# A change to a kernel

A Trainium2 kernel in raw Bass. Each change is traced through the code before it is run; then its result is given, and at the end why.

## The inputs

From the reference program:

~~~python
kernel_name = 'mk_cond_resid_d2_seqx_r2_c152d2'
~~~

The reference program's inputs, by name, type and shape:

~~~text
x: float32 [4, 1024, 1024]
fside_BxSx1_0: float32 [4, 1024, 1]
cond_2048: float32 [4, 1024]
L1_cond_W_emb: float32 [1024, 2048]
L1_cond_b_emb: float32 [2048]
L1_cond_g_norm: float32 [1024]
L1_cond_W_qkv: float32 [1024, 3072]
L1_cond_g_q: float32 [64]
L1_cond_g_k: float32 [64]
L1_cond_W_out: float32 [1024, 1024]
~~~

## The kernel

This version passes the check below. Parts that the changes do not touch are left out, as marked.

~~~python
from contextlib import ExitStack
import concourse.bass as bass
from concourse import mybir
F32 = mybir.dt.float32
F32R = mybir.dt.float32r
BF16 = mybir.dt.bfloat16
I32 = mybir.dt.int32
U8 = mybir.dt.uint8
ALU = mybir.AluOpType
ACT = mybir.ActivationFunctionType
AX = mybir.AxisListType.X
P = 128
LOWEST = -3.4028234663852886e38
SIGN = -2147483648
def wait(e, sem, value):
    if not isinstance(value, int) or value > 0:
        e.wait_ge(sem, value)
def wait_apart(e, sem, value, passed):
    e.wait_ge(sem, value)
    if not isinstance(value, int):
        e.sem_inc(passed, 1)
def cond_block(nc, x, s_in, cond, w_emb, b_emb, g_norm, w_qkv, g_q, g_k, w_out, out, ctx):
    B, N, D = x.shape
    T = N // P
    KT = D // P
    DH = g_q.shape[0]
    HEADS = D // DH
    PAIRS = HEADS // 2
# ... lines 29 to 32 left out
    EPS = 1e-6
    HALF = N // 2
# ... lines 35 to 37 left out
    def sem(name):
        return ctx.enter_context(nc.semaphore(name))
    def sb(name, shape, dt=F32):
        return ctx.enter_context(nc.sbuf_tensor(name, shape, dt))
# ... lines 42 to 44 left out
    sq = sb("sq", [P, 4, DH])
    qkn = sb("qkn", [P, 2, 6, DH])
# ... lines 47 to 58 left out
    small = {n: sb(n, [P, w]) for n, w in dict(
        ss=8, rs=8, half4=4, rl=T, kmx=T, knm=T, kz=T, krz=T, kw=T, cnt=8, tot4=4, tot=1, neq=1, reach=1,
        pre=1, r0=1, rank=1, carry=1, ssx=T, rsx=T).items()}
    ss, rs, half4, rl = (small[n] for n in ("ss", "rs", "half4", "rl"))
# ... lines 63 to 78 left out
    vh = inner.enter_context(nc.sbuf_tensor("vh", [P, 2, T, 2, DH + 1], F32R))
    vl = inner.enter_context(nc.sbuf_tensor("vl", [P, 2, T, 2, DH + 1], F32R))
# ... lines 81 to 88 left out
    inner.enter_context(nc.sbuf_tensor("below_wf", [P, N], F32))
    wf = inner.enter_context(nc.sbuf_tensor("wf", [P, KT, 3, P], F32))
    vhf = inner.enter_context(nc.sbuf_tensor("vhf", [P, 2, T, 2, DH + 1], F32))
    inner.enter_context(nc.sbuf_tensor("below_wo", [P, 2 * T * 2 * (DH + 1)], F32))
# ... lines 93 to 97 left out
    inner.enter_context(nc.sbuf_tensor("below_xtmp", [P, N], F32))
# ... lines 99 to 102 left out
    inner.enter_context(nc.sbuf_tensor("below_xlo", [P, KT * N + 3 * N], F32))
    xlo = inner.enter_context(nc.sbuf_tensor("xlo", [P, 6, HALF], F32R))
    inner.enter_context(nc.sbuf_tensor("below_xlo2", [P, 2 * N], F32))
# ... lines 106 to 118 left out
        return x67[:, t - 6, :] if t >= 6 else xin[side(b)][:, t % 2, :]
    def low_at(k):
        return xlo[:, k, :] if k < 6 else xlo2[:, k - 6, :]
    def full_at(k):
        return xtmp[:, k, :] if k < 6 else pf[:, 2, (k - 6) * HALF:(k - 5) * HALF]
    def tri(b):
        return scn[side(b)][:, 3 * P:4 * P]
    params = spare[0:NC + 24, 0:P]
    gqk = spare[:, 2 * P:3 * P].rearrange("p (a d) -> p a d", a=2)
    w_full, w_high, w_low = (a[:].rearrange("p k s c -> p (k s c)") for a in (wf, wh, wl))
    tb = otok[:].rearrange("p t c -> p (t c)")
    mask = xr[1][:].rearrange("p a n -> p (a n)").bitcast(BF16)
    ones = stage[:].rearrange("p a n -> p (a n)").bitcast(BF16)[:, 0:HALF]
    mask_cuts = [0, 3072, 5632, 7168, T * N]
    cond_rows = pf[0:B, 0:2, :]
    xres, yout = pf[:, 0, :], pf[:, 1, :]
    pst = ctx.enter_context(nc.psum_tensor("pst", [P, 4, HALF], F32))
    ppv = ctx.enter_context(nc.psum_tensor("ppv", [P, 2, HALF], F32))
    pax = ctx.enter_context(nc.psum_tensor("pax", [P, 2, HALF], F32))
    paxr = pax[:].bitcast(F32R)
    d_par, d_wemb, d_gqk, d_s, d_tb, d_w, d_wo = (
        sem(n) for n in ("d_par", "d_wemb", "d_gqk", "d_s", "d_tb", "d_w", "d_wo"))
    d_key = [sem(f"d_key{t}") for t in range(T)]
    d_xin = [sem(f"d_xin{t}") for t in range(2)]
    d_x67 = [sem(f"d_x67{t}") for t in range(2)]
    d_x1 = [sem(f"d_x1{t}") for t in range(2)]
    d_res = [sem(f"d_res{t}") for t in range(2)]
    d_y = [sem(f"d_y{t}") for t in range(2)]
    c_pool, c_cst, c_par, c_parT, c_cnd, c_rows, c_cndT = (
        sem(n) for n in ("c_pool", "c_cst", "c_par", "c_parT", "c_cnd", "c_rows", "c_cndT"))
    k_max, k_key, k_exp, k_diag = sem("k_max"), sem("k_key"), sem("k_exp"), sem("k_diag")
    passed = sem("passed")
    y_mask, y_sum, y_up = sem("y_mask"), sem("y_sum"), sem("y_up")
    z_init, z_cnt, z_sum, z_tot, z_up = (sem(n) for n in ("z_init", "z_cnt", "z_sum", "z_tot", "z_up"))
    f_dve, f_tri, f_x1, f_sq, f_rs, f_xr, f_xt, f_ev = (
        sem(n) for n in ("f_dve", "f_tri", "f_x1", "f_sq", "f_rs", "f_xr", "f_xt", "f_ev"))
# ... lines 155 to 160 stand in the diff
    o_wi, o_mm, o_add = sem("o_wi"), sem("o_mm"), sem("o_add")
    d_ost, d_oe = sem("d_ost"), sem("d_oe")
    d_oin = [sem(f"d_oin{t}") for t in range(2)]
    w_h, w_l, f_lo, c_one, a_vs = (sem(n) for n in ("w_h", "w_l", "f_lo", "c_one", "a_vs"))
    d_wst, d_w2, d_wos, c_tri = sem("d_wst"), sem("d_w2"), sem("d_wos"), sem("c_tri")
    d_xst = sem("d_xst")
    d_xl = [sem(f"d_xl{r}") for r in range(2)]
    oT_scr = nc.dram_tensor("oT_scr", [D, N], F32, kind="Internal").ap()
    xl_scr = nc.dram_tensor("xl_scr", [T, P, KT * P], F32, kind="Internal").ap()
    xl_parts = xl_scr.rearrange("t p (k c) -> p t k c", k=KT)
    w_scr = nc.dram_tensor("w_scr", [PAIRS, P, 2, KT * 3 * P], F32, kind="Internal").ap()
    wo_scr = nc.dram_tensor("wo_scr", [P, KT, N], F32, kind="Internal").ap()
    oT_pairs = oT_scr.rearrange("(i p) n -> p i n", p=P)
    x_v = x.rearrange("b (p t) n -> b p t n", t=T)
    out_v = out.rearrange("b (p t) n -> b p t n", t=T)
    wqkv_v = w_qkv.rearrange("(k p) (s i c) -> p k s i c", p=P, s=3, i=PAIRS)
    def qkv_bank(alone, t):
        return ppv[:, 0, :] if alone and t % 2 else pax[:, 0, :]
    def row_banks(hh, alone=False):
        return pst[:, 2:4, :] if hh else pax if alone else pst[:, 0:2, :]
    def evicted(hh):
        return heads_t if hh else ostg
    def max_banks(alone, j):
        return ppv if alone and (j + j // T) % 2 else pax
    early = xhf[:, 0:KT - 1, HALF:N]
    def late(b, t):
        at = heads_t[:] if t % 2 else vhf[:, b % 2].rearrange("p t h d -> p (t h d)")
        return at[:, 0:(KT - 1) * P].rearrange("p (k c) -> p k c", c=P)
    def heads_of(b, k, t):
        if k == KT - 1:
            return ostg[:, t * P:(t + 1) * P]
        return early[:, k, t * P:(t + 1) * P] if t < 4 else late(b, t)[:, k, :]
    CST = 2
    class Sync:
        def __init__(self, e):
            self.e = e
# ... lines 197 to 222 left out
        def full_w(self, n):
            wait(self.e, d_wst, 32 * n)
# ... lines 225 to 260 left out
        def boundary(self, ob, fb, kb):
# ... lines 262 to 274 left out
            for t in range(T):
# ... lines 276 to 282 left out
                if fb is not None and t == 0:
                    wait(e, c_cnd, int(ob is None))
# ... lines 285 to 325 left out
        def pair(self, b, i, par, search, prep, first):
            e, gp = self.e, PAIRS * b + i
            if first:
# ... lines 329 to 331 left out
            if prep:
                for t in range(2):
                    self.load_xl(gp + 1, t)
            if not first:
# ... lines 336 to 339 left out
            if prep:
                for t in range(2, T):
                    self.load_xl(gp + 1, t)
                wait_apart(e, a_qkv, T * (gp + 2), passed)
# ... lines 344 to 360 left out
    class Pool:
        def __init__(self, e):
            self.e = e
        def setup(self):
# ... lines 365 to 375 left out
            e.memset(vh[:].bitcast(F32).rearrange("p a t h d -> p (a t h) d")[:, :, DH:DH + 1], 1.0).then_inc(c_one, 1)
            e.memset(vl[:].bitcast(F32).rearrange("p a t h d -> p (a t h) d")[:, :, DH:DH + 1], 0.0).then_inc(c_one, 1)
            e.sem_inc(t_lo, CST)
            e.wait_ge(d_gqk, 32)
            e.tensor_tensor(gain_qk[:], gqk[:, 0, :], gqk[:, 1, :], ALU.mult).then_inc(a_g, 1)
# ... lines 381 to 386 left out
            for k in range(KT):
                cols = slice(k * P, (k + 1) * P)
                w = e.tensor_tensor(wo[0][:, k, cols], wo[0][:, k, cols], ident, ALU.add)
            w.then_inc(o_wi, 1)
        def split_w(self, n, c):
            e, cols = self.e, slice(c * N, (c + 1) * N)
            e.wait_ge(w_h, 3 * n + c + 1)
            e.tensor_tensor(w_low[:, cols], w_full[:, cols], w_high[:, cols].bitcast(F32),
                            ALU.subtract).then_inc(w_l, 1)
        def low(self, gp, hh, kt):
            e, w = self.e, T * (2 * gp + hh) + kt
            e.wait_ge(t_ex, CST + w + 1)
            e.tensor_tensor(pl[:, w % 3, :], pf[:, w % 3, :], ph[:, w % 3, :].bitcast(F32),
                            ALU.subtract).then_inc(t_lo, 1)
        def keys_tile(self, b, t):
            e, k = self.e, T * b + t
            wait_apart(e, k_key, 3 * k + 3, passed)
            e.affine_select(out=keys[:, t, :], in_=keys[:, t, :], compare_op=ALU.not_equal, fill=LOWEST,
                            base=t, pattern=[[-1, N]], channel_multiplier=T).then_inc(k_diag, 1)
            wait_apart(e, k_diag, k + 1, passed)
        def search_alone(self, b):
            pass
        def feature_scale(self, b, t):
            e, n = self.e, T * b + t
            e.wait_ge(f_sq, n + 1)
            e.tensor_scalar(rsx[:, t:t + 1], ssx[:, t:t + 1], 1.0 / D, EPS, ALU.mult, ALU.add).then_inc(f_rs, 1)
            e.wait_ge(f_rs, 2 * n + 1)
            e.tensor_tensor(rsx[:, t:t + 1], rsx[:, t:t + 1], half4[:, 0:1], ALU.pow).then_inc(f_rs, 1)
        def feature_low(self, b, g, k):
            e, cols = self.e, slice(g * HALF, (g + 1) * HALF)
            e.wait_ge(f_ev, 2 * KT * b + KT * g + k + 1)
            e.tensor_tensor(low_at(k), full_at(k), xh[:, k, cols].bitcast(F32), ALU.subtract).then_inc(f_lo, 1)
        def boundary(self, ob, fb, kb):
# ... lines 420 to 427 left out
                e.affine_select(out=tri(fb), in_=tri(fb), compare_op=ALU.is_gt, fill=0.0, base=0,
                                pattern=[[1, P]], channel_multiplier=-1).then_inc(c_tri, 1)
            for t in range(4):
                self.feature_scale(fb, t)
            for k in range(KT):
                self.feature_low(fb, 0, k)
                if k == 3:
                    self.feature_scale(fb, 4)
            self.feature_scale(fb, 5)
            self.prep_tile(gp, 0, fb % 2)
            self.feature_scale(fb, 6)
            self.prep_tile(gp, 1, fb % 2)
            self.feature_scale(fb, 7)
            self.prep_scale(gp, 2)
            for k in range(2):
                self.feature_low(fb, 1, k)
            self.prep_scale(gp, 3)
            for k in range(2, KT):
                self.feature_low(fb, 1, k)
            self.prep_parts(gp, 2, fb % 2)
            self.prep_parts(gp, 3, fb % 2)
            for t in range(4, T):
                self.prep_tile(gp, t, fb % 2)
            if kb is not None:
                for t in range(T):
                    self.keys_tile(kb, t)
            if fb == 0:
                for c in range(3):
                    self.split_w(1, c)
        def minus_row(self, b, par):
            e = self.e
            e.wait_ge(a_row, 2 * b + 1)
            e.memset(sA[par][DH:DH + 1, 2:4, :].bitcast(F32), -1.0).then_inc(a_row, 1)
            e.wait_ge(a_row, 2 * b + 2)
        def zero_row(self, gp, par):
# ... lines 463 to 502 stand in the diff
                    e.wait_ge(o_mm, 2 * T * b)
                    ones_col = vh[:].bitcast(F32).rearrange("p a t h d -> p a (t h) d")[:, 1 - par, :, DH:DH + 1]
                    e.memset(ones_col, 1.0).then_inc(c_one, 1)
                    e.wait_ge(c_one, b + 2)
                else:
                    e.wait_ge(w_l, 6)
                self.minus_row(b, 1 - par)
            if prep:
                e.wait_ge(t_pv, CST + 2 * T * gp)
                if gp + 1 < PAIRS:
                    e.wait_ge(w_l, 3 * (gp + 2))
                e.wait_ge(a_zero, gp + 1)
# ... lines 515 to 528 stand in the diff
                if prep and gp + 2 < PAIRS and t in (10, 12, 14):
                    self.split_w(gp + 2, (t - 10) // 2)
        def finish(self):
            pass
    class Scalar:
        def __init__(self, e):
            self.e = e
        def setup(self):
            e = self.e
            for t in range(T):
                self.keys_tile(0, t)
            e.wait_ge(c_pool, 3)
            e.activation(carry[:], half4[:, 0:1], ACT.Copy).then_inc(t_ex, CST)
            e.wait_ge(c_par, 1)
            e.activation(paramsT[:], pax[:, 0, 0:NC + 24], ACT.Copy).then_inc(c_parT, 1)
            for c in range(3):
                self.split_w(0, c)
        def split_w(self, n, c):
            e, cols = self.e, slice(c * N, (c + 1) * N)
            e.wait_ge(d_w, 48 * (n + 1))
            e.activation(w_high[:, cols], w_full[:, cols], ACT.Copy).then_inc(w_h, 1)
        def keys_tile(self, b, t):
            e, k = self.e, T * b + t
            e.wait_ge(k_max, 2 * k + 2)
            e.activation(keys[:, t, :], keys[:, t, :], ACT.Exp, bias=knm[:, t:t + 1],
                         accum_out=kz[:, t:t + 1]).then_inc(k_exp, 1)
        def search_alone(self, b):
            e = self.e
            e.wait_ge(c_cnd, 1)
            e.activation(cond_rows[:, 0, :], pst[0:B, 2:4, :].rearrange("b a n -> b (a n)"), ACT.Copy)
            e.activation(cond_rows[:, 1, :], ppv[0:B, :, :].rearrange("b a n -> b (a n)"), ACT.Copy).then_inc(c_rows, 1)
        def feature_squares(self, b, t):
            e = self.e
            e.wait_ge(f_x1, T * b + t + 1)
            e.activation(tb, x_at(b, t), ACT.Square, accum_out=ssx[:, t:t + 1]).then_inc(f_sq, 1)
        def feature_rows(self, b, t):
# ... lines 565 to 568 left out
            e.activation(xr[side(b)][:, t % 4, :], x_at(b, t), ACT.Copy,
# ... lines 570 to 580 left out
        def boundary(self, ob, fb, kb):
# ... lines 582 to 600 left out
            self.prep_tile(gp, par, 0, True)
            self.feature_squares(fb, 6)
            self.prep_tile(gp, par, 1, True)
# ... lines 604 to 606 left out
            self.prep_tile(gp, par, 2, True)
            self.prep_tile(gp, par, 3, True)
# ... lines 609 to 613 left out
                e.wait_ge(d_x1[j], 16 * (T // 2) * (fb + 1))
            if ob is None:
                e.wait_ge(d_wos, 16)
            self.stack_tile(gp, par, 0)
            self.stack_tile(gp, par, 1)
            self.rows_below(gp, par)
            if kb is not None:
                self.keys_tile(kb, 0)
                self.keys_tile(kb, 1)
            for t in range(4, T):
                self.prep_tile(gp, par, t, True)
                self.stack_tile(gp, par, t - 2)
                if kb is not None:
                    for k in ([2], [3, 4], [5, 6], [7])[t - 4]:
                        self.keys_tile(kb, k)
            self.stack_tile(gp, par, 6)
            self.stack_tile(gp, par, 7)
            if fb == 0:
                for c in range(3):
                    self.split_w(1, c)
            self.max_row(gp, par, 0, True)
        def rows_below(self, gp, par):
            e, some = self.e, allp[DH:DH + 1, None, :].broadcast_to([1, 2 * T, P])
            for hh, row, done in ((2, -1.0, a_row), (0, 0.0, a_zero)):
                e.activation(sA[par][DH:DH + 1, hh:hh + 2, :].rearrange("p a (t n) -> p (a t) n", t=T), some, ACT.Copy,
                             scale=0.0, bias=row).then_inc(done, 1)
        def search_tot(self, z, bank=0):
            e = self.e
            e.wait_ge(z_sum, z + 1)
            wait(e, z_up, 3 * z)
            e.activation(tot4[:], pax[:, bank, 6 * DH:6 * DH + 4], ACT.Copy, accum_out=tot[:]).then_inc(z_tot, 1)
        def prep_tile(self, gp, par, t, alone=False, z=None):
            e, u = self.e, T * gp + t
            bank = qkv_bank(alone, t)
            e.wait_ge(a_qkv, u + 1)
            if z is not None:
# ... lines 650 to 660 stand in the diff
            src = pax[:, 1, :].rearrange("p (h c) -> p h c", h=4)
            cols = slice(t * P, (t + 1) * P)
            e.activation(sB[par][:, :, cols], src, ACT.Copy)
            e.activation(sA[par][0:DH, 2:4, cols], src[DH:P, 2:4, :], ACT.Copy)
            e.activation(sA[par][0:DH, 0:2, cols], src[0:DH, 0:2, :], ACT.Copy).then_inc(a_ev, 1)
        def max_row(self, gp, par, hh, alone=False):
            e = self.e
            e.wait_ge(m_row, 2 * gp + hh + 1)
            e.activation(sA[par][DH:DH + 1, hh, :],
                         row_banks(hh, alone)[DH:DH + 1, :, :].rearrange("p a b -> p (a b)"), ACT.Copy).then_inc(m_ev, 1)
        def exp(self, gp, hh, kt, b=None):
            e, w = self.e, T * (2 * gp + hh) + kt
            e.wait_ge(t_st, w + 1)
            e.wait_ge(t_pv, CST + w - 2)
            src = pst[:, 2 * (kt % 2):2 * (kt % 2) + 2, :].rearrange("p a b -> p (a b)")
            e.activation(ph[:, w % 3, :], src, ACT.Exp, scale=DH ** -0.5).then_inc(t_eh, 1)
            if b and w % 3 == 0:
                e.wait_ge(o_add, 2 * T * b)
            if b and w % 3 == 1:
                for c in range(2):
                    e.wait_ge(d_y[c], 16 * T * b)
            e.activation(pf[:, w % 3, :], src, ACT.Exp, scale=DH ** -0.5).then_inc(t_ex, 1)
        def out_move(self, gp, hh, stored):
            e, g = self.e, 2 * gp + hh
            e.wait_ge(t_pv, CST + T * (g + 1))
            if hh == 0:
                e.wait_ge(d_ost, 32 * stored + 16)
            e.activation(evicted(hh)[0:DH + 1, :], ppv[0:DH + 1, :, :].rearrange("p a b -> p (a b)"),
                         ACT.Copy).then_inc(t_mv, 1)
        def out_rows(self, gp, h):
            e = self.e
            e.wait_ge(t_ot, 2 * gp + h + 1)
            e.activation(ostg[:, h * HALF:(h + 1) * HALF], pax[:, 1, :], ACT.Copy).then_inc(t_oe, 1)
        def pair(self, b, i, par, search, prep, first):
            e, gp = self.e, PAIRS * b + i
            z = STEPS * b + 4 * i
            before = [step_before(b, i, t) if search else None for t in range(T)]
            new = b if first else None
            if first:
# ... lines 700 to 704 left out
            if prep:
                self.prep_tile(gp + 1, 1 - par, 0)
            self.exp(gp, 0, 1, new)
            if not first:
                self.out_rows(gp - 1, 0)
            self.exp(gp, 0, 2, new)
            if not first:
                self.out_rows(gp - 1, 1)
            if prep:
                self.prep_tile(gp + 1, 1 - par, 1)
            self.exp(gp, 0, 3)
            if prep:
                self.stack_tile(gp + 1, 1 - par, 0)
                self.prep_tile(gp + 1, 1 - par, 2, z=before[2])
                self.stack_tile(gp + 1, 1 - par, 1)
            for t in range(2, T - 1):
                if prep:
                    self.prep_tile(gp + 1, 1 - par, t + 1, z=before[t + 1])
# ... lines 723 to 725 left out
                if search and not prep and t == 2:
                    self.search_tot(z)
            if prep:
                self.stack_tile(gp + 1, 1 - par, T - 2)
            self.out_move(gp, 0, (PAIRS - 1) * b + i)
            if search and not prep:
                self.search_tot(z + 1)
            if prep:
                self.stack_tile(gp + 1, 1 - par, T - 1)
            self.exp(gp, 1, 1)
            for t in range(T, 2 * T - 2):
                self.exp(gp, 1, t + 2 - T)
                if prep and gp + 2 < PAIRS and t in (8, 10, 12):
                    self.split_w(gp + 2, (t - 8) // 2)
                if search and not prep and t == 11:
                    self.search_tot(z + 2)
            if prep:
                self.max_row(gp + 1, 1 - par, 0)
            self.out_move(gp, 1, None)
            if search and not prep:
# ... lines 746 to 748 left out
    class Vector:
# ... lines 750 to 761 left out
        def conditioning(self):
# ... lines 763 to 766 left out
            e.tensor_tensor(gain[:], pax[:, 1, 0:16 * B].rearrange("p (k b) -> p k b", b=B), bias,
                            ALU.add).then_inc(c_cndT, 1)
            e.wait_ge(c_cndT, 1)
            g = paramsT[:, NC + 16:NC + 24].unsqueeze(2).broadcast_to([P, KT, B])
            e.scalar_tensor_tensor(gain[:, 0:KT, :], gain[:, 0:KT, :], 1.0, g, ALU.add, ALU.mult).then_inc(c_cndT, 1)
        def keys_first(self, b, t):
            e, k, c = self.e, T * b + t, slice(t, t + 1)
            e.wait_ge(d_key[t], 16 * (b + 1))
            e.tensor_reduce(kmx[:, c], keys[:, t, :], axis=AX, op=ALU.max).then_inc(k_max, 1)
            e.wait_ge(k_max, 2 * k + 1)
            e.tensor_scalar(knm[:, c], kmx[:, c], -1.0, None, ALU.mult).then_inc(k_max, 1)
        def keys_last(self, b, t):
            e, k, c = self.e, T * b + t, slice(t, t + 1)
# ... lines 780 to 783 left out
            e.scalar_tensor_tensor(kw[:, c], krz[:, c], 1.0 / N ** 0.5, s_sb[:, bass.ds(b, 1), t],
                                   ALU.mult, ALU.mult).then_inc(k_key, 1)
            e.wait_ge(d_tb, 16 * (b + 1))
            e.wait_ge(k_key, 3 * k + 2)
            e.scalar_tensor_tensor(keys[:, t, :], tb[:], kw[:, c], keys[:, t, :], ALU.mult, ALU.mult).then_inc(k_key, 1)
        def search_init(self, b, alone=False):
            e = self.e
            e.wait_ge(k_diag, T * (b + 1))
            e.memset(prefix, 0 if alone else -1)
            e.memset(reach[:], float(N * N))
            if alone:
# ... lines 795 to 798 left out
        def search_count(self, z, c):
# ... lines 800 to 802 left out
            e.tensor_scalar(trash[:], kv, thr_f, None, ALU.is_ge, ALU.add,
# ... lines 804 to 814 left out
        def search_alone(self, b):
# ... lines 816 to 819 left out
            with e.Fori(0, STEPS // UNROLL) as q:
                for r in range(UNROLL):
# ... lines 822 to 840 left out
                    e.tensor_reduce(tot[:], pst[:, 0, :], axis=AX, op=ALU.add).then_inc(y_up, 1)
                    e.wait_ge(y_up, n + 5)
                    e.tensor_scalar(acc[:], tot[:], TOPK - 0.5, None, ALU.is_ge).then_inc(y_up, 1)
                    wait_apart(e, y_up, n + 6, passed)
                    e.copy_predicated(reach[:], acc[:], tot[:])
                    e.copy_predicated(state[:], acc[:].broadcast_to([P, 3]), ahead[:, 1, :]).then_inc(y_up, 1)
                    wait_apart(e, y_up, n + 7, passed)
        def ties(self, b, c):
# ... lines 849 to 852 left out
            e.tensor_scalar(trash[:], kv[:, c * CHUNK:(c + 1) * CHUNK], thr_f, None, ALU.is_equal,
                            ALU.add, accum_out=cnt[:, 4 + c:5 + c]).then_inc(f_dve, 1)
        def ranks(self, b):
            e, n = self.e, F_STEPS * b
            e.wait_ge(f_tri, b + 1)
            e.tensor_reduce(neq[:], ppv[:, 0, 4:8], axis=AX, op=ALU.add).then_inc(f_dve, 1)
            e.tensor_reduce(pre[:], ppv[:, 0, 0:4], axis=AX, op=ALU.add).then_inc(f_dve, 1)
            e.wait_ge(f_dve, n + 6)
            e.scalar_tensor_tensor(r0[:], pre[:], neq[:], reach[:], ALU.subtract, ALU.add).then_inc(f_dve, 1)
            e.wait_ge(f_dve, n + 7)
            e.tensor_scalar(rank[:], r0[:], -1.0, float(TOPK), ALU.mult, ALU.add).then_inc(f_dve, 1)
# ... lines 864 to 910 left out
                    self.add_half(ob, 12)
            self.add_half(ob, 13)
            for j in range(2 * T):
                self.row_max(gp, j, True)
                if j in (6, 13):
                    self.add_half(ob, 14 + (j > 6))
        def finalise_tile(self, b, t):
            e, n, r = self.e, F_STEPS * b + 8 + 4 * t, side(b)
            if t > 0:
                e.tensor_copy(carry[:], scn[r][:, N - 1:N]).then_inc(f_dve, 1)
            else:
                e.memset(carry[:], 0.0).then_inc(f_dve, 1)
            wait(e, f_x1, T * b + t)
            e.tensor_scalar(eqm[r][:], keys[:, t, :], thr_f, None, ALU.is_equal).then_inc(f_dve, 1)
            e.wait_ge(f_dve, n + 2)
            e.tensor_tensor_scan(scn[r][:], eqm[r][:], eqm[r][:], carry[:], ALU.add, ALU.max).then_inc(f_dve, 1)
            e.wait_ge(f_dve, n + 3)
            e.scalar_tensor_tensor(eqm[r][:], scn[r][:], rank[:], eqm[r][:], ALU.is_le, ALU.mult).then_inc(f_dve, 1)
            if t < 6:
                e.wait_ge(d_xin[t % 2], 16 * (3 * b + t // 2 + 1))
            else:
                e.wait_ge(d_x67[t % 2], 16 * (b + 1))
            e.scalar_tensor_tensor(x_at(b, t), keys[:, t, :], thr_f, x_at(b, t),
                                   ALU.is_gt, ALU.add).then_inc(f_x1m, 1)
            e.wait_ge(f_dve, n + 4)
            e.wait_ge(f_x1m, T * b + t + 1)
            e.tensor_tensor(x_at(b, t), x_at(b, t), eqm[r][:], ALU.add).then_inc(f_x1, 1)
        def add_half(self, b, q):
            if b is None:
                return
            e, t, c = self.e, q // 2, q % 2
            e.wait_ge(o_mm, 2 * T * b + q + 1)
            e.wait_ge(d_res[c], 16 * (T * b + t + 1))
            wait(e, d_y[c], 16 * (T * b + t))
            cols = slice(c * HALF, (c + 1) * HALF)
# ... lines 946 to 954 stand in the diff
                e.wait_ge(m_s, v + c + 1)
                e.tensor_reduce(mx2[:, j // T, j % T, c:c + 1], max_banks(alone, j)[:, c, :], axis=AX,
                                op=ALU.max).then_inc(m_mx, 1)
            if j % T == T - 1:
                e.wait_ge(m_mx, v + 2)
                e.tensor_reduce(mz[:, j // T, DH:DH + T], mx2[:, j // T, :, :], axis=AX, op=ALU.max).then_inc(m_cb, 1)
        def normalise(self, gp, hh):
            e, g = self.e, 2 * gp + hh
            e.wait_ge(t_tk, g + 1)
            ov = ppv[:, :, 0:4 * (DH + 1)].rearrange("p a (q d) -> p a q d", q=4)
            rv = rl[:].rearrange("p (a q) -> p a q", a=2)
            e.reciprocal(rv, ov[:, :, :, DH]).then_inc(t_rl, 1)
            e.wait_ge(t_rl, g + 1)
            for a in range(2):
                i = e.tensor_tensor(otok[:, 4 * a:4 * a + 4, hh * DH:(hh + 1) * DH], ov[:, a, :, 0:DH],
                                    rv[:, a, :].unsqueeze(2).broadcast_to([P, 4, DH]), ALU.mult)
            i.then_inc(t_on, 1)
        def pair(self, b, i, par, search, prep, first):
            gp = PAIRS * b + i
            if search and first:
                self.search_init(b + 1)
            z = STEPS * b + 4 * i
            before = [step_before(b, i, t) if search else None for t in range(T)]
            if not first:
                self.normalise(gp - 1, 0)
            if before[0] is not None:
                self.search_update(before[0])
            if not first:
                self.normalise(gp - 1, 1)
            for t in range(T):
                if prep:
# ... lines 986 to 991 stand in the diff
                    self.search_count(z + t // 2, 2 * (t % 2) + 1)
            if prep:
                for j in range(2 * T):
                    self.row_max(gp + 1, j)
            else:
                self.normalise(gp, 0)
                if search:
                    self.search_update(z + 3)
        def finish(self):
            pass
    class Tensor:
        def __init__(self, e):
            self.e = e
        def setup(self):
            e = self.e
            e.wait_ge(d_par, 48)
            e.wait_ge(c_pool, 4)
            e.transpose(pax[:, 0, 0:NC + 24], params, ident[0:NC + 24, 0:NC + 24]).then_inc(c_par, 1)
            e.wait_ge(c_parT, 1)
            e.wait_ge(c_cst, 1)
            e.matmul(ppv[:, 1, 0:P], ident, ident, start=True, stop=True).then_inc(t_pv, CST)
        def search_alone(self, b):
            e = self.e
            e.wait_ge(c_pool, 7)
            cuts = mask_cuts[1:]
            def sums(z):
                for j in range(T * N // HALF):
                    c = sum(j * HALF >= cut for cut in cuts)
                    e.wait_ge(y_mask, len(cuts) * z + c + 1)
                    i = e.matmul(pst[:, 0, :], ones[:, 0:P], mask[:, j * HALF:(j + 1) * HALF],
                                 start=(j == 0), stop=(j == T * N // HALF - 1))
                i.then_inc(y_sum, 1)
            with e.Fori(0, STEPS // UNROLL - 1) as q:
                for r in range(UNROLL):
                    sums(UNROLL * q + r)
                    for _ in range(WARM):
# ... lines 1028 to 1034 left out
            for j in range(2 * KT):
                i = e.transpose(pax[:, 1, j * B:(j + 1) * B], rows[:, j * P:(j + 1) * P], ident[0:B, 0:B])
# ... lines 1037 to 1067 left out
        def boundary(self, ob, fb, kb):
# ... lines 1069 to 1082 left out
            self.prep_tile(gp, 0, True)
            self.prep_tile(gp, 1, True)
            self.project(ob, 10)
            self.transpose_tile(gp, 0)
            self.prep_tile(gp, 2, True)
            self.prep_tile(gp, 3, True)
# ... lines 1089 to 1092 left out
            self.prep_tile(gp, 4, True)
            self.transpose_tile(gp, 2)
            self.prep_tile(gp, 5, True)
            self.transpose_tile(gp, 3)
            self.prep_tile(gp, 6, True)
            self.project(ob, 12, 5, 8)
            self.transpose_tile(gp, 4)
            self.prep_tile(gp, 7, True)
# ... lines 1101 to 1116 left out
        def before(self, b):
            e = self.e
            e.wait_ge(f_dve, F_STEPS * b + 4)
            wait(e, c_tri, 2 * b)
            e.matmul(ppv[:, 0, 0:4], tri(b), cnt[:, 4:8], start=True, stop=True)
            e.matmul(ppv[:, 0, 4:8], allp[:], cnt[:, 4:8], start=True, stop=True).then_inc(f_tri, 1)
        def features(self, b, g, ob, q):
            e = self.e
            e.wait_ge(f_xr, T * b + 4 * g + 4)
            if g:
                e.wait_ge(a_v, T * PAIRS * b + 4)
            for k in range(KT):
                n = 2 * KT * b + KT * g + k
                if k > 1 or g:
                    e.wait_ge(f_ev, n - 1)
                for j in range(4):
                    i = e.transpose(ppv[:, k % 2, j * P:(j + 1) * P], xr[side(b)][:, j, k * P:(k + 1) * P], ident)
                i.then_inc(f_xt, 1)
                self.project(ob, q, k, k + 1)
        def project(self, b, q, lo=0, hi=KT):
            if b is None:
                return
            e, t, c = self.e, q // 2, q % 2
            if lo == 0:
                if t >= 4 and c == 0:
                    e.wait_ge(d_oin[t % 2], 16 * (2 * b + t // 2 - 1))
                if q >= 4:
                    e.wait_ge(o_add, 2 * T * b + q - 3)
            for k in range(lo, hi):
                i = e.matmul(pst[:, q % 4, :], heads_of(b, k, t), wo[b % 2][:, k, c * HALF:(c + 1) * HALF],
                             start=(k == 0), stop=(k == KT - 1), skip_group_check=True)
            if hi == KT:
                i.then_inc(o_mm, 1)
        def prep_tile(self, gp, t, alone=False, z=None, lo=0, hi=3 * KT):
            e, u, b = self.e, T * gp + t, gp // PAIRS
            if lo == 0:
                if t == 0 and gp < PAIRS:
                    e.wait_ge(w_l, 3 * (gp + 1))
                elif t == 0:
# ... lines 1156 to 1161 stand in the diff
                    e.wait_ge(f_ev, 2 * KT * (b + 1))
            for n in range(lo, hi):
                m, k = n // KT, n % KT
                if n == 2 * KT and alone:
                    e.wait_ge(f_lo, 2 * KT * b + KT * (t // 4 + 1))
                elif n == 2 * KT:
                    e.wait_ge(d_xl[t % 2], 16 * (T * (gp - b - 1) // 2 + t // 2 + 1))
                low = low_at(k)[:, (t % 4) * P:(t % 4 + 1) * P] if alone else xl[:, t % 2, k, :]
                a, w = ((xh[:, k, t * P:(t + 1) * P], wh), (xh[:, k, t * P:(t + 1) * P], wl), (low, wh))[m]
                i = e.matmul(qkv_bank(alone, t)[:, 0:6 * DH], a, w[:, k, :, :].rearrange("p s c -> p (s c)"),
                             start=(n == 0), stop=(n == 3 * KT - 1), skip_group_check=True)
            if hi == 3 * KT:
                i.then_inc(a_qkv, 1)
                if z is not None:
                    self.search_sum(z)
        def search_sum(self, z, bank=0):
            e = self.e
            e.wait_ge(z_cnt, CST + 4 * z + 4)
            e.matmul(pax[:, bank, 6 * DH:6 * DH + 4], allp[:], cnt[:, 0:4], start=True, stop=True).then_inc(z_sum, 1)
        def transpose_tile(self, gp, t):
            e, u = self.e, T * gp + t
            e.wait_ge(a_lo, u + 1)
            if t > 0:
                e.wait_ge(a_ev, u)
            for h in range(4):
                i = e.transpose(paxr[:, 1, h * P:(h + 1) * P], stage[:, h, :], identr[:])
            i.then_inc(a_tr, 1)
        def score_max(self, gp, par, j, alone=False):
            e, v = self.e, 4 * T * gp + 2 * j
            if j == 0:
                e.wait_ge(a_ev, T * (gp + 1))
                e.wait_ge(a_row, 2 * (gp // PAIRS) + 1 + (gp % PAIRS > 0))
                e.wait_ge(a_zero, gp + 1)
            elif alone and j == T + 1:
                e.wait_ge(m_ev, 2 * gp + 1)
            hh, qt = j // T, j % T
            for c in range(2):
                if j == T and alone or j and not alone:
                    e.wait_ge(m_mx, v + c - 1)
                elif alone and j > 1 and j != T + 1:
                    e.wait_ge(m_mx, v + c - 3)
                e.matmul(max_banks(alone, j)[:, c, :], sA[par][0:DH + 1, hh, qt * P:(qt + 1) * P],
                         sA[par][0:DH + 1, 2 + hh, c * HALF:(c + 1) * HALF], start=True, stop=True).then_inc(m_s, 1)
        def max_row(self, gp, hh, alone=False):
            e = self.e
            e.wait_ge(m_cb, 2 * gp + hh + 1)
            for q in range(T):
                i = e.matmul(row_banks(hh, alone)[0:DH + 1, q // 4, (q % 4) * P:(q % 4 + 1) * P],
                             mz[:, hh, q:q + DH + 1], identr[:], start=True, stop=True)
            i.then_inc(m_row, 1)
        def scores(self, gp, par, hh, kt):
            e, w = self.e, T * (2 * gp + hh) + kt
            if kt == 0:
                e.wait_ge(m_ev, 2 * gp + hh + 1)
            e.wait_ge(t_ex, CST + w - 1)
            for m, (op, k) in enumerate(((sA[par], DH + 1), (sB[par], P))):
                for c in range(2):
                    i = e.matmul(pst[:, 2 * (kt % 2) + c, :], op[0:k, 2 + hh, kt * P:(kt + 1) * P],
                                 op[0:k, hh, c * HALF:(c + 1) * HALF], start=(m == 0), stop=(m == 1),
                                 skip_group_check=True)
            i.then_inc(t_st, 1)
# ... lines 1223 to 1229 stand in the diff
                else:
                    e.wait_ge(t_on, CST + 2 * gp)
            e.wait_ge(t_eh, w + 1)
            for m, v in enumerate((vh, vl)):
                for c in range(2):
                    e.matmul(ppv[0:DH + 1, c, :], v[:, par, kt, hh, :], ph[:, w % 3, c * HALF:(c + 1) * HALF],
                             start=(kt == 0 and m == 0), stop=False, skip_group_check=True)
            e.wait_ge(t_lo, CST + w + 1)
            for c in range(2):
                if c and between is not None:
                    between()
                i = e.matmul(ppv[0:DH + 1, c, :], vh[:, par, kt, hh, :], pl[:, w % 3, c * HALF:(c + 1) * HALF],
                             start=False, stop=(kt == T - 1), skip_group_check=True)
            i.then_inc(t_pv, 1)
        def out_tokens(self, gp, hh):
            e, g = self.e, 2 * gp + hh
            e.wait_ge(t_mv, 2 * gp + 2)
            e.wait_ge(t_on, CST + g)
            for q in range(T):
                c = (q % 4) * (DH + 1)
                i = e.transpose(ppv[:, q // 4, c:c + DH + 1], evicted(hh)[0:DH + 1, q * P:(q + 1) * P],
                                ident[0:DH + 1, 0:DH + 1])
            i.then_inc(t_tk, 1)
        def out_rows(self, gp, h):
            e = self.e
            if h == 0:
                e.wait_ge(t_on, CST + 2 * gp + 2)
            else:
                e.wait_ge(t_oe, 2 * gp + 1)
            for t in range(4):
                i = e.transpose(pax[:, 1, t * P:(t + 1) * P], otok[:, 4 * h + t, :], ident)
            i.then_inc(t_ot, 1)
        def pair(self, b, i, par, search, prep, first):
            e, gp = self.e, PAIRS * b + i
            z = STEPS * b + 4 * i
# ... lines 1265 to 1271 left out
            slots = {8: [None, 0, 1], 9: [2, 3, None], 10: [4, 5, None], 11: [6, 7, None], 12: [8, 9, None],
                     13: [10, 11, None], 14: [12, 13, "row"], 15: [14, 15, None]} if prep else {}
            if first and b > 0:
                e.wait_ge(o_add, 2 * T * b - 2)
            self.scores(gp, par, 0, 0)
            if not first:
# ... lines 1278 to 1281 left out
            if prep:
                self.prep_tile(gp + 1, 0, hi=12)
            if not first:
                self.out_tokens(gp - 1, 1)
            e.wait_ge(t_ex, CST + 2 * T * gp)
            if first and b > 0:
                e.wait_ge(o_add, 2 * T * b)
            self.max_row(gp, 1)
            if prep:
                self.prep_tile(gp + 1, 0, lo=12)
# ... lines 1292 to 1295 left out
            if not first:
                self.out_rows(gp - 1, 0)
            for t in range(2 * T):
                gap = slots.get(t, [None] * 3)
                if t + 2 < 2 * T and not (prep and t == 1):
# ... lines 1301 to 1303 left out
                if t == 0 and not first:
                    self.out_rows(gp - 1, 1)
                if prep and t == 0:
                    self.prep_tile(gp + 1, 1)
                    self.scores(gp, par, 0, 3)
                    self.prep_tile(gp + 1, 2, hi=8)
                    if not first:
                        e.wait_ge(t_oe, 2 * gp)
                    self.transpose_tile(gp + 1, 0)
                    self.prep_tile(gp + 1, 2, z=before[2], lo=8)
                if prep and t == 1:
                    self.transpose_tile(gp + 1, 1)
                if prep and 1 <= t <= T - 3:
                    self.prep_tile(gp + 1, t + 2, z=before[t + 2])
                    self.transpose_tile(gp + 1, t + 1)
                if prep and t == T - 1:
                    self.transpose_tile(gp + 1, T - 1)
                fill(gap[2])
                if search and not prep and t in (2, 7, 11):
# ... lines 1323 to 1330 left out
    f_x1m = sem("f_x1m")
# ... lines 1332 to 1375 left out
~~~

## The check

Each version is built for the chip and then run in the instruction-level simulator with its race detector on. The run must end, and the outputs must be finite and agree with the reference within bounds. A version can fail by a data race, a semaphore race, a deadlock, NaN or inf, wrong values, a read of memory that it has not written, or a refusal by the build. The simulator fills memory that was never written with NaN and refuses most reads of bytes that still belong to an earlier tile.

## Change 1, to the kernel above

~~~diff
--- before.py
+++ after.py
@@ -155,6 +155,7 @@
     a_qkv, a_sq, a_v, a_ss, a_rs, a_hi, a_lo, a_tr, a_ev, a_row, a_zero, a_g, a_qk = (
         sem(n) for n in ("a_qkv", "a_sq", "a_v", "a_ss", "a_rs", "a_hi", "a_lo", "a_tr", "a_ev", "a_row",
                          "a_zero", "a_g", "a_qk"))
+    a_ms, a_vh = sem("a_ms"), sem("a_vh")
     m_s, m_mx, m_cb, m_row, m_ev = (sem(n) for n in ("m_s", "m_mx", "m_cb", "m_row", "m_ev"))
     t_st, t_eh, t_ex, t_lo, t_pv, t_mv, t_tk, t_rl, t_on, t_ot, t_oe = (
         sem(n) for n in ("t_st", "t_eh", "t_ex", "t_lo", "t_pv", "t_mv", "t_tk", "t_rl", "t_on", "t_ot", "t_oe"))
@@ -463,40 +464,41 @@
             e = self.e
             e.memset(sA[par][DH:DH + 1, 0:2, :].bitcast(F32), 0.0).then_inc(a_zero, 1)
             e.wait_ge(a_zero, gp + 1)
-        def prep_tile(self, gp, t, par):
+        def prep_tile(self, gp, t, par, alone=True):
             self.prep_scale(gp, t)
-            self.prep_parts(gp, t, par)
+            self.prep_parts(gp, t, par, alone)
         def prep_scale(self, gp, t):
             e, u = self.e, T * gp + t
             cols = slice(4 * (t % 2), 4 * (t % 2) + 4)
             qk = qkn[:, t % 2, 0:4]
-            wait_apart(e, a_ss, u + 1, passed)
-            e.tensor_scalar(rs[:, cols], ss[:, cols], 1.0 / DH, EPS, ALU.mult, ALU.add).then_inc(a_rs, 1)
-            e.wait_ge(a_rs, 4 * u + 1)
+            wait_apart(e, a_ms, u + 1, passed)
             e.tensor_tensor(rs[:, cols], rs[:, cols], half4[:], ALU.pow).then_inc(a_rs, 1)
             wait_apart(e, a_qk, u + 1, passed)
-            e.wait_ge(a_rs, 4 * u + 2)
+            e.wait_ge(a_rs, 3 * u + 1)
             e.tensor_tensor(qk, qk, rs[:, cols].unsqueeze(2).broadcast_to([P, 4, DH]), ALU.mult).then_inc(a_rs, 1)
-            e.wait_ge(a_rs, 4 * u + 3)
+            e.wait_ge(a_rs, 3 * u + 2)
             e.tensor_tensor(qk[:, 0:2, :], qk[:, 0:2, :], gain_qk[:].unsqueeze(1).broadcast_to([P, 2, DH]),
                             ALU.mult).then_inc(a_rs, 1)
-        def prep_parts(self, gp, t, par):
+        def prep_parts(self, gp, t, par, alone=True):
             e, u = self.e, T * gp + t
             st, qk, v = stage, qkn[:, t % 2, 0:4], qkn[:, t % 2, 4:6]
             wait(e, a_tr, u)
-            e.wait_ge(a_rs, 4 * u + 4)
+            e.wait_ge(a_rs, 3 * u + 3)
             e.tensor_copy(st[:, 0:2, 0:DH], qk[:, 0:2, :])
             e.tensor_copy(st[:, 2:4, DH:P], qk[:, 2:4, :]).then_inc(a_hi, 1)
             e.wait_ge(a_hi, u + 1)
             e.tensor_tensor(st[:, 0:2, DH:P], qk[:, 0:2, :], st[:, 0:2, 0:DH].bitcast(F32), ALU.subtract)
             e.tensor_tensor(st[:, 2:4, 0:DH], qk[:, 2:4, :], st[:, 2:4, DH:P].bitcast(F32),
                             ALU.subtract).then_inc(a_lo, 1)
-            e.wait_ge(a_v, u + 1)
-            e.tensor_tensor(vl[:, par, t, :, 0:DH], v, vh[:, par, t, :, 0:DH].bitcast(F32),
-                            ALU.subtract).then_inc(a_vs, 1)
+            if alone:
+                e.wait_ge(a_v, u + 1)
+                e.tensor_tensor(vl[:, par, t, :, 0:DH], v, vh[:, par, t, :, 0:DH].bitcast(F32),
+                                ALU.subtract).then_inc(a_vs, 1)
         def pair(self, b, i, par, search, prep, first):
             e, gp = self.e, PAIRS * b + i
-            e.wait_ge(a_vs, T * (gp + 1))
+            e.wait_ge(a_lo, T * (gp + 1))
+            if first:
+                e.wait_ge(a_vs, T * (b + 1))
             e.wait_ge(t_lo, CST + 2 * T * gp)
             if first:
                 if b > 0:
@@ -515,14 +517,14 @@
                 self.zero_row(gp + 1, 1 - par)
             self.low(gp, 0, 0)
             if prep:
-                self.prep_tile(gp + 1, 0, 1 - par)
+                self.prep_tile(gp + 1, 0, 1 - par, False)
             self.low(gp, 0, 1)
             self.low(gp, 0, 2)
             if prep:
-                self.prep_tile(gp + 1, 1, 1 - par)
+                self.prep_tile(gp + 1, 1, 1 - par, False)
             for t in range(2, T):
                 if prep:
-                    self.prep_tile(gp + 1, t, 1 - par)
+                    self.prep_tile(gp + 1, t, 1 - par, False)
                 self.low(gp, (t + 1) // T, (t + 1) % T)
             for t in range(T + 1, 2 * T):
                 self.low(gp, 1, t - T)
@@ -650,11 +652,16 @@
                 self.search_tot(z)
             wait(e, a_ss, u)
             e.activation(sq[:].rearrange("p h d -> p (h d)"), bank[:, 0:4 * DH], ACT.Square).then_inc(a_sq, 1)
+            vp, qp = bank[:, 4 * DH:6 * DH].rearrange("p (h d) -> p h d", h=2), qkn[:, t % 2].rearrange("p h d -> p (h d)")
+            if not alone:
+                e.activation(vh[:, par, t, :, 0:DH], vp, ACT.Copy).then_inc(a_vh, 1)
             wait(e, a_lo, u - 1)
-            wait(e, a_vs, u - 1)
-            e.activation(qkn[:, t % 2].rearrange("p h d -> p (h d)"), bank[:, 0:6 * DH], ACT.Copy).then_inc(a_qk, 1)
-            e.activation(vh[:, par, t, :, 0:DH], bank[:, 4 * DH:6 * DH].rearrange("p (h d) -> p h d", h=2),
-                         ACT.Copy).then_inc(a_v, 1)
+            if alone:
+                wait(e, a_vs, T * (gp // PAIRS) + t - 1)
+                e.activation(qp, bank[:, 0:6 * DH], ACT.Copy).then_inc(a_qk, 1)
+                e.activation(vh[:, par, t, :, 0:DH], vp, ACT.Copy).then_inc(a_v, 1)
+            else:
+                e.activation(qp[:, 0:4 * DH], bank[:, 0:4 * DH], ACT.Copy).then_inc(a_qk, 1)
         def stack_tile(self, gp, par, t):
             e, u = self.e, T * gp + t
             e.wait_ge(a_tr, u + 1)
@@ -946,9 +953,18 @@
             e.tensor_tensor(yout[:, cols], pst[:, q % 4, :], xres[:, cols], ALU.add).then_inc(o_add, 1)
         def prep_sums(self, gp, t):
             e, u = self.e, T * gp + t
+            cols = slice(4 * (t % 2), 4 * (t % 2) + 4)
             e.wait_ge(a_sq, u + 1)
-            wait(e, a_rs, 4 * u - 7)
-            e.tensor_reduce(ss[:, 4 * (t % 2):4 * (t % 2) + 4], sq[:], axis=AX, op=ALU.add).then_inc(a_ss, 1)
+            e.tensor_reduce(ss[:, cols], sq[:], axis=AX, op=ALU.add).then_inc(a_ss, 1)
+            wait(e, a_rs, 3 * u - 4)
+            e.wait_ge(a_ss, u + 1)
+            e.tensor_scalar(rs[:, cols], ss[:, cols], 1.0 / DH, EPS, ALU.mult, ALU.add).then_inc(a_ms, 1)
+        def value_low(self, gp, par, t):
+            e, u = self.e, T * gp + t
+            e.wait_ge(a_vh, u + 1 - T * (gp // PAIRS + 1))
+            v = pax[:, 0, 4 * DH:6 * DH].rearrange("p (h d) -> p h d", h=2)
+            e.tensor_tensor(vl[:, par, t, :, 0:DH], v, vh[:, par, t, :, 0:DH].bitcast(F32),
+                            ALU.subtract).then_inc(a_v, 1)
         def row_max(self, gp, j, alone=False):
             e, v = self.e, 4 * T * gp + 2 * j
             for c in range(2):
@@ -986,6 +1002,8 @@
                     self.prep_sums(gp + 1, t)
                 if t > 0 and before[t] is not None:
                     self.search_update(before[t])
+                if prep:
+                    self.value_low(gp + 1, 1 - par, t)
                 if search:
                     self.search_count(z + t // 2, 2 * (t % 2))
                 if search:
@@ -1156,6 +1174,8 @@
                     e.wait_ge(d_w2, 32 * (gp - PAIRS + 1))
                 elif t > 1 or not alone:
                     e.wait_ge(a_v, u - 1 if alone else u)
+                    if not alone:
+                        e.wait_ge(a_qk, u)
                 if alone and t == 0:
                     e.wait_ge(f_ev, 2 * KT * b + KT)
                 elif alone and t == 4:
@@ -1223,7 +1243,10 @@
         def values(self, gp, par, hh, kt, between=None):
             e, w = self.e, T * (2 * gp + hh) + kt
             if kt == 0:
-                e.wait_ge(a_vs, T * (gp + 1))
+                if gp % PAIRS:
+                    e.wait_ge(a_v, T * (gp + 1))
+                else:
+                    e.wait_ge(a_vs, T * (gp // PAIRS + 1))
                 e.wait_ge(c_one, gp // PAIRS + 1 + (gp % PAIRS > 0 or gp == 0))
                 if hh:
                     e.wait_ge(t_mv, 2 * gp + 1)
~~~

### Trace

1. Hunks in order.
 - New semaphores `a_ms`, `a_vh`.
 - Pool `prep_tile`/`prep_parts`: gain `alone`. The mean step leaves Pool. `a_rs` now counts 3 per tile. The `vl` subtraction and `a_vs` remain only when alone.
 - Pool `pair`: waits `a_lo`, plus `a_vs` when first. The three `prep_tile` calls pass False.
 - Scalar `prep_tile`: in the pair form `vh` is written first (`a_vh`), then only q/k are copied (`a_qk`). In the alone form both copies stay, with a new `a_vs` value.
 - Vector: `prep_sums` also writes `rs` (`a_ms`). New `value_low` reads `pax[:, 0, 256:384]` and `vh`, writes `vl`, and increments `a_v`.
 - Vector `pair`: calls `value_low(gp + 1, 1 - par, t)` after the search update.
 - Tensor `prep_tile`: also waits `a_qk >= u`. `values` waits `a_v` or `a_vs`.

2. `a_rs` arithmetic. For tile u, Pool produces 3u+1 (pow), 3u+2 (rs multiply) and 3u+3 (gain). The waits are 3u+1 before the multiply, 3u+2 before the gain and 3u+3 in `prep_parts`. In `prep_sums`, `wait(e, a_rs, 3 * u - 4)` must cover tile u-2's read of `rs`, which is its second increment, 3(u-2)+2 = 3u-4. That matches. The reduce into `ss` has no `a_rs` wait now, but `ss` is read only by Vector's own `tensor_scalar` of tile u-2. Is that read finished when tile u overwrites `ss`? Tile u-1's `wait_ge(a_ss, u)` lies between, and the reduce that raises it is issued after that read. Pool waits `a_ms >= u+1` before reading `rs`. These counts hold.

3. `a_vh`. Tiles not alone number u - T*(b+1) before tile u, for i >= 1. With T=8, b=0, gp=1, t=0: u=8 and the wait is 9-8=1, the first increment. For gp=1, t=7: 16-8=8. For b=1 one more group of eight is subtracted. Correct.

4. `a_vs`. It gets eight increments per batch. The alone wait is T*b+t-1, so at b=0, t=2 it is 1, which is tile 0, the previous user of `qkn` side 0. At b=1, t=0 it is 7, which is tile 6 of the last boundary. Tensor and Pool use T*(b+1). The v half of `qkn` is written only in the alone form, so nothing else needs protection there.

5. Does `a_v`, now raised by two engines, make a semaphore race? From Scalar to Vector: the first `value_low` waits `a_vh`, which Scalar raises after its eight alone `a_v` increments. From Vector to Scalar: Tensor's `values` in the last pair waits `a_v >= T*(gp+1)`, and the next boundary's `a_qkv` comes later on Tensor, which Scalar awaits. Both handovers are ordered.

6. Does a circular wait appear? Vector at t runs `prep_sums` (needs `a_sq`), then the search update (needs `search_tot`, which Scalar runs before the square), then `value_low` (needs `a_vh`, directly after the square). Tensor's next tile waits `a_v >= u` and `a_qk >= u`. Scalar's q/k copy waits `a_lo >= u-1`, from Pool on tile u-2, which needs `a_tr >= u-2`, an earlier transpose. No cycle shows.

7. `vh` and `vl` overwrites. For i >= 1, side 1-par was last read by `values` of pair gp-1. Tensor issues the prep of gp+1 after those, and matmuls complete in order, so `a_qkv` then `a_vh` cover the new writes. `vhf` appears to share space with `vh`, but the projections precede that prep on Tensor too. The operands of `value_low` are legal: one fp32 PSUM input, one SBUF input, SBUF output.

8. PSUM bank of `value_low` against Scalar. After `a_vh` fires for tile u, Vector reads columns 256:384 of `pax[:, 0]`. Scalar goes on to `e.activation(qp[:, 0:4 * DH], bank[:, 0:4 * DH], ACT.Copy)` on the same bank, waiting only for `a_lo >= u-1`. At u=9 that is 8, already reached from the boundary. Neither instruction waits on the other. The Trainium skill's PSUM page says two engines in one bank and quadrant at once collide, read with read included. This is a first unordered pair, though whether the simulator counts two reads is not certain from the code.

9. Who next writes `pax[:, 0]` after `value_low`? For t = 1..7 it is Tensor's `prep_tile`, guarded by `a_v >= u` and `a_qk >= u`. For the last tile, t=7 of gp+1, the next writer is `score_max(gp + 1, ..., j=0)` at slot 8, `max_banks(False, 0)` = `pax`, c=0, whole bank 0.
 Its waits are `a_ev >= T*(gp+2)`, `a_row` and `a_zero`. The `m_mx` wait needs `j and not alone`, which is false at j=0. Formerly `a_ev` covered every reader of the tile, because the tile's readers were all on Scalar ahead of `stack_tile`. Now one is on Vector.

10. Could `a_ev` still imply `value_low(7)`? The chain back is: stack of tile 7, `a_tr`, `transpose_tile` waiting `a_lo`, Pool's `prep_parts(..., False)`, then `a_rs`, `a_ms` and `a_qk`. `a_ms` comes from `prep_sums(7)`, which Vector issues before `value_low(7)`. Pool's `a_v` wait is now under `if alone`. The `a_v` wait in `values` is T*(gp+1), for the current pair, one pair behind. On Tensor, the search counts raised after `value_low(7)` are awaited only by a later sum. So nothing printed orders the Vector read of `pax[:, 0, 256:384]` before the matmul into `pax[:, 0, 0:512]`. The unprinted lines of Tensor's `pair` are unchanged and predate this reader. The same gap recurs in every prepared pair.

11. Remaining place: `prep_tile` with t=0 of a later pair has no `a_v` wait, but Vector's own `row_max` reads follow `value_low(7)` and close it for later bank users.

12. Weighing: the counts, the cycle check and the semaphore handovers hold. Two hazards remain, both on `pax` bank 0 through the new Vector read. The stronger is a read against the `score_max` write with no ordering path, present on every prepared pair. The other is the simultaneous Scalar and Vector reads of one bank. Values may well come out right in timing, since much work separates tile 7 from slot 8, but a race detector should object first. The forecast is a data race on PSUM.

Verdict before the run: it fails with a data race (chance of passing: 14 in 100).

### Result

The version failed with a data race.

~~~text
PsumBankConflict: PSUM bank conflict (core 0): DVE READ(pax) and the earlier Activation READ(pax) both use PSUM bank 6, partitions 0-31, and nothing orders them: the earlier instruction is Activation instruction #131 and engine DVE is only synchronized with Activation instructions through #130.
Prior Instruction I-6989 : ACT Activation wait:S[a_lo]>=7 out=[dt.float32@qkn_set:[[768, 128], [1, 256]]] in=[dt.float32@pax_set:[[1024, 128], [1, 256]], 0, 1, 0] func=ActivationFunctionType.Copy  update:S[a_qk]++1
Current Instruction I-13431 : DVE TensorTensor wait:S[a_vh]>=1 out=[dt.float32r@vl_set+1040:[[2080, 128], [65, 2], [1, 64]]] in=[dt.float32@pax_set+256:[[1024, 128], [1, 128]], dt.float32@vh_set+1040:[[2080, 128], [65, 2], [1, 64]]] op=AluOpType.subtract  update:S[a_v]++1
~~~

## Trying a fix

Step 8 found this: instruction #131 is the Activation q/k copy raising a_qk, and the DVE subtract, waiting only a_vh>=1, is synchronized through #130. `value_low` must wait for that copy. Steps 9 and 10's unordered `score_max` write needs its own a_v wait.

~~~diff
--- before.py
+++ after.py
@@ -962,5 +962,5 @@
         def value_low(self, gp, par, t):
             e, u = self.e, T * gp + t
-            e.wait_ge(a_vh, u + 1 - T * (gp // PAIRS + 1))
+            e.wait_ge(a_qk, u + 1)
             v = pax[:, 0, 4 * DH:6 * DH].rearrange("p (h d) -> p h d", h=2)
             e.tensor_tensor(vl[:, par, t, :, 0:DH], v, vh[:, par, t, :, 0:DH].bitcast(F32),
@@ -1212,4 +1212,5 @@
                 e.wait_ge(a_ev, T * (gp + 1))
                 e.wait_ge(a_row, 2 * (gp // PAIRS) + 1 + (gp % PAIRS > 0))
+                e.wait_ge(a_v, T * (gp + 1))
                 e.wait_ge(a_zero, gp + 1)
             elif alone and j == T + 1:
~~~

The q/k copy follows the `vh` copy on Scalar, so `a_qk >= u + 1` covers both. `a_v >= T * (gp + 1)` puts all eight `value_low` reads before `score_max` overwrites the bank. The new risk is a circular wait, but Scalar's copy of tile u needs nothing that Vector does after `value_low` of tile u. Left-out lines may still hide a second fault, so passing is likely but not sure. Chance of passing: 83 in 100.

The patched version passed the check.

The run confirms that both added waits together pass the check; the patched version was not run on a chip. It cures the reported fault, since Vector's read now follows Scalar's last read of the tile. The `score_max` line was not tested alone. The patch gives up overlapping the `vl` subtraction with the q/k copy. Nothing printed waits for `a_vh` now, and Tensor's `a_qk` wait has become redundant, because `a_v` follows `a_qk`.

## Why change 1 failed

The deciding rule is in the Trainium skill's PSUM page: two engines must not access one bank and quadrant at once, two reads included. Before the change Scalar did all the prep reads of this bank, so its queue kept them apart, and `a_ev` covered them for `score_max`.

A run on a chip could go wrong if the reads overlap: the page reports `PSUM_COLLISION` and mostly wrong data for colliding readers.

The trace in hindsight. The forecast was right. Step 8 decided it: it named the reported pair, though its example u=9 is one tile after the reported u=8. Its doubt whether "the simulator counts two reads" is settled: it does. Step 12's ranking of the `score_max` hazard as "The stronger" one is neither borne out nor refuted by the run. By the printed lines both pairs are unordered, and the checker reported the two reads, at tile 0 of the prepared pair, before tile 7 and `score_max` matter. The patched version closes the second hazard (steps 9 and 10) with `e.wait_ge(a_v, T * (gp + 1))` in `score_max`. Step 7's remark that `vhf` "appears to share space" with `vh` rests on left-out lines.

To carry over. When a change lets a second engine read a PSUM bank, check that its read is ordered, before or after, against every access of the other engines to the same bank and quadrant, reads included, and that the next writer there waits for the new reader.
